# Splitting the shared load semaphore of the attention weights and biases into three, with finer waits and later value-bias loads

A Trainium2 kernel in raw Bass, reviewed for correctness before it was run.

## The reference

~~~python
import numpy as np
import jax
import jax.numpy as jnp
def _softmax(x, axis=-1):
    return jax.nn.softmax(x, axis=axis)
def _gelu(x):
    return jax.nn.gelu(x, approximate=True)
def _silu(x):
    return jax.nn.silu(x)
def _sigmoid(x):
    return jax.nn.sigmoid(x)
def _layernorm(x, axis=-1, eps=1e-05):
    m = jnp.mean(x, axis=axis, keepdims=True)
    v = jnp.var(x, axis=axis, keepdims=True)
    return (x - m) / jnp.sqrt(v + eps)
def _scatter_add(tgt, idx, src, axis=0):
    return tgt.at[idx].add(src)
def _segment_sum(src, seg, n):
    return jax.ops.segment_sum(src, seg, n)
kernel_name = 'mk_seq_preln_d1_jaxref_r4_7b5705'
def setup_inputs(seed: int=0):
    np.random.seed(seed)
    _w = jnp.asarray
    def _L0_attn_setup():
        import jax, jax.numpy as jnp
        import numpy as np
        D_MODEL = 512
        N_HEADS = 32
        N_KV_HEADS = 8
        D_K = D_MODEL // N_HEADS
        REPS = N_HEADS // N_KV_HEADS
        B, S = (2, 512)
        key = jax.random.key(seed)
        ks = jax.random.split(key, 6)
        sd = 1.0 / np.sqrt(D_MODEL)
        return {'x': jax.random.normal(ks[0], (B, S, D_MODEL), jnp.float32), 'Wq': jax.random.normal(ks[1], (D_MODEL, N_HEADS * D_K), jnp.float32) * sd, 'bq': jnp.zeros((N_HEADS * D_K,), jnp.float32), 'Wk': jax.random.normal(ks[2], (D_MODEL, N_KV_HEADS * D_K), jnp.float32) * sd, 'bk': jnp.zeros((N_KV_HEADS * D_K,), jnp.float32), 'Wv': jax.random.normal(ks[3], (D_MODEL, N_KV_HEADS * D_K), jnp.float32) * sd, 'bv': jnp.zeros((N_KV_HEADS * D_K,), jnp.float32), 'Wo': jax.random.normal(ks[4], (N_HEADS * D_K, D_MODEL), jnp.float32) * sd, 'bo': jnp.zeros((D_MODEL,), jnp.float32)}
    _L0_attn_in = _L0_attn_setup()
    def _L0_ffn_setup():
        import jax, jax.numpy as jnp
        import numpy as np
        NUM_EXPERTS_PER_TOK = 2
        key = jax.random.key(seed)
        k1, k2, k3, k4 = jax.random.split(key, 4)
        B, S, D, O, E = (4, 512, 512, 512, 8)
        x = jax.random.normal(k1, (B, S, D), dtype=jnp.float32)
        gate_w = jax.random.normal(k2, (E, D), dtype=jnp.float32) * (1.0 / np.sqrt(D))
        expert_w = jax.random.normal(k3, (E, O, D), dtype=jnp.float32) * (1.0 / np.sqrt(D))
        expert_b = jax.random.normal(k4, (E, O), dtype=jnp.float32) * 0.01
        return {'x': x, 'gate_w': gate_w, 'expert_w': expert_w, 'expert_b': expert_b}
    _L0_ffn_in = _L0_ffn_setup()
    _d = {'L0_attn_x': _L0_attn_in['x'], 'L0_attn_Wq': _L0_attn_in['Wq'], 'L0_attn_bq': _L0_attn_in['bq'], 'L0_attn_Wk': _L0_attn_in['Wk'], 'L0_attn_bk': _L0_attn_in['bk'], 'L0_attn_Wv': _L0_attn_in['Wv'], 'L0_attn_bv': _L0_attn_in['bv'], 'L0_attn_Wo': _L0_attn_in['Wo'], 'L0_attn_bo': _L0_attn_in['bo'], 'L0_ffn_gate_w': _L0_ffn_in['gate_w'], 'L0_ffn_expert_w': _L0_ffn_in['expert_w'], 'L0_ffn_expert_b': _L0_ffn_in['expert_b']}
    _x0 = _d['L0_attn_x']
    _d['L0_attn_x'] = jax.random.normal(jax.random.fold_in(jax.random.key(seed), 1), (1, 2048, 512), dtype=_x0.dtype)
    del _x0
    return _d
def reference(L0_attn_x, L0_attn_Wq, L0_attn_bq, L0_attn_Wk, L0_attn_bk, L0_attn_Wv, L0_attn_bv, L0_attn_Wo, L0_attn_bo, L0_ffn_gate_w, L0_ffn_expert_w, L0_ffn_expert_b):
    def _L0_attn_ref(x, Wq, bq, Wk, bk, Wv, bv, Wo, bo):
        import jax, jax.numpy as jnp
        import numpy as np
        D_MODEL = 512
        N_HEADS = 32
        N_KV_HEADS = 8
        D_K = D_MODEL // N_HEADS
        REPS = N_HEADS // N_KV_HEADS
        B, S = (2, 512)
        b, s, _ = x.shape
        Q = (x @ Wq + bq).reshape(b, s, N_HEADS, D_K).transpose(0, 2, 1, 3)
        K = (x @ Wk + bk).reshape(b, s, N_KV_HEADS, D_K).transpose(0, 2, 1, 3)
        V = (x @ Wv + bv).reshape(b, s, N_KV_HEADS, D_K).transpose(0, 2, 1, 3)
        K = jnp.repeat(K, REPS, axis=1)
        V = jnp.repeat(V, REPS, axis=1)
        scores = jnp.einsum('bhqd,bhkd->bhqk', Q, K) / jnp.sqrt(jnp.float32(D_K))
        attn = jax.nn.softmax(scores, axis=-1)
        out = jnp.einsum('bhqk,bhkd->bhqd', attn, V)
        out = out.transpose(0, 2, 1, 3).reshape(b, s, N_HEADS * D_K)
        return out @ Wo + bo
    def _L0_ffn_ref(x, gate_w, expert_w, expert_b):
        import jax, jax.numpy as jnp
        import numpy as np
        NUM_EXPERTS_PER_TOK = 2
        B, S, D = x.shape
        xf = x.reshape(B * S, D)
        gate_logits = xf @ gate_w.T
        top_vals, top_idx = jax.lax.top_k(gate_logits, NUM_EXPERTS_PER_TOK)
        w = jax.nn.softmax(top_vals.astype(jnp.float32), axis=-1).astype(x.dtype)
        y_all = jnp.einsum('td,eod->teo', xf, expert_w) + expert_b[None, :, :]
        y_sel = jnp.take_along_axis(y_all, top_idx[:, :, None], axis=1)
        out = jnp.sum(y_sel * w[:, :, None], axis=1)
        return out.reshape(B, S, -1)
    x = L0_attn_x
    x = x + _L0_attn_ref(_layernorm(x, axis=-1), L0_attn_Wq, L0_attn_bq, L0_attn_Wk, L0_attn_bk, L0_attn_Wv, L0_attn_bv, L0_attn_Wo, L0_attn_bo)
    x = x + _L0_ffn_ref(_layernorm(x, axis=-1), L0_ffn_gate_w, L0_ffn_expert_w, L0_ffn_expert_b)
    return x
_drawn_inputs = setup_inputs
def setup_inputs(seed=0):
    import zlib
    import numpy as np
    out = dict(_drawn_inputs(seed))
    spreads = {'L0_attn_bq': (0.0, 0.312),
     'L0_attn_bk': (0.0, 0.8),
     'L0_attn_bv': (0.0, 0.1),
     'L0_attn_bo': (0.0, 0.1)}
    factors = {'L0_ffn_expert_b': 8.0}
    for name, (base, spread) in spreads.items():
        noise = np.random.default_rng([zlib.crc32(name.encode()), seed]).standard_normal(out[name].shape)
        drawn = base * np.exp(spread * noise) if base else spread * noise
        out[name] = jnp.asarray(drawn.astype(out[name].dtype))
    for name, factor in factors.items():
        out[name] = (out[name] * factor).astype(out[name].dtype)
    return out
~~~

## The kernel before

This version passed the check below.

Parts that the change does not touch are left out, as marked.

~~~python
from contextlib import ExitStack
import concourse.bass as bass
from concourse import mybir
ALU = mybir.AluOpType
ACT = mybir.ActivationFunctionType
AX = mybir.AxisListType
F32 = mybir.dt.float32
BF16 = mybir.dt.bfloat16
U32 = mybir.dt.uint32
F32R = mybir.dt.float32r
P = 128
EPS = 1e-5
def preln_attention_moe(nc, x, Wq, bq, Wk, bk, Wv, bv, Wo, bo, gate_w, expert_w, expert_b, out):
    _, T, D = x.shape
    E = gate_w.shape[1]
    KVD = Wk.shape[1]
    DK = 16
    G = KVD // DK
    REP = D // KVD
    KD = D // P
    CH = 512
    NC = T // CH
    TT = CH // P
    NKT = T // P
    NKC = T // CH
    N = G * NC
    SCALE = DK ** -0.5
    CROW = 3 * DK
    ROWS = CROW + 2
    HALVES = (0, 64)
    NQD = NKD = 3 * len(HALVES)
    PROJ = [(0, 0)] + [(0, u) for u in range(1, 5)] + [(c, 0) for c in range(1, NC)]
    EARLY = len(PROJ)
    PROJ += [(c, u) for c in range(1, NC) for u in (1, 2, 4, 3)]
    LAST = len(PROJ) - 1
    PROJ_BANK = [u if p < EARLY else [0, 1, 6, 7][u - 1] for p, (c, u) in enumerate(PROJ)]
    SLOTS = 4
    KSLOTS = 4
    BEHIND = 2
    SPLIT, MAX_T = 9, 10
    PRING = 16
    UNITS = NKT * REP
    SBANKS = [0, 1, 7]
    RING = [("score", u) for u in range(UNITS)]
# ... lines 45 to 47 left out
    MUNITS = REP * TT * NKC // 2
    AHEAD = MUNITS - 2 * SPLIT
    def maximum_of(i, kt):
        return (i + 1, AHEAD + 2 * kt) if kt < SPLIT else (i + 2, 2 * (kt - SPLIT))
    NS = 2 * T // P + E - 1
    SR = 4
    PADS = E - 1
    NX = E * NKT + PADS
    FILL = 5
    TOK, FIRST, DIFF, RSTD, NMR, W = D, D + 1, D + 2, D + 4, D + 5, D + 6
    NO_TOKEN = 4.0 * T - 1.0
    EARLY_C = 2
    S1 = 2 * EARLY_C * TT - E + 1
    COUNTED = (EARLY_C - 1, NC - 1)
    TRING = 8
    S_EARLY = 2 * EARLY_C * TT + E - 1
    BLO = 32
    BROWS = BLO + E
    slots_x = nc.dram_tensor("slots_x", [NX * P, W], F32).ap()
    y_rows = nc.dram_tensor("y_rows", [2 * T, D], F32).ap()
    we_his = nc.dram_tensor("we_his", [E, KD, P, D], F32).ap()
    q_parts = nc.dram_tensor("q_parts", [2, D, T], F32).ap()
    k_parts = nc.dram_tensor("k_parts", [2, KVD, T], F32).ap()
    at_parts = nc.dram_tensor("at_parts", [2, D, T], F32).ap()
    sums_rec = nc.dram_tensor("sums_rec", [REP, CH], F32).ap()
# ... lines 73 to 75 left out
    with ExitStack() as ctx:
        def sb(name, shape, dt=F32):
            return ctx.enter_context(nc.sbuf_tensor(name, shape, dt))
        def in_turn(*turns):
            made = []
            for turn in turns:
                with ExitStack() as stack:
                    made.append([stack.enter_context(nc.sbuf_tensor(name, shape, dt)) for name, shape, dt in turn])
            return made
        def sem(name):
            return ctx.enter_context(nc.semaphore(name))
        bank = ctx.enter_context(nc.psum_tensor("bank", [P, 8, CH], F32))
# ... lines 88 to 92 left out
        ident = sb("ident", [P, P])
        bq_sb = sb("bq_sb", [P, KD])
        bk_sb = sb("bk_sb", [P, 1])
        bo_sb = sb("bo_sb", [P, D])
        ones = sb("ones", [P, P])
# ... lines 98 to 151 left out
        (shift, negated_sb), = in_turn([("shift", [REP * TT, 2, P], F32R), ("negated", [REP * TT, P], F32)])
        xg1 = sb("xg1", [P, D])
        negated = negated_sb[:, :]
        (xT, parts, qf), = in_turn(
            [("xT", [P, NC, KD, CH], F32), ("parts", [P, 5, 2, CH], F32R), ("qf", [P, 5, CH], F32)])
        with nc.sbuf_tensor("we_raw", [P, E, KD, D], F32) as we_raw:
            pass
        we_lo = sb("we_lo", [P, E, KD, D], F32R)
        (wo_raw, wo_hi), (wo_lo,) = in_turn(
            [("wo_raw", [P, KD, D], F32), ("wo_hi", [P, KD, D], F32R)],
            [("wo_lo", [P, KD, D], F32R)])
        xs = sb("xs", [P, SR, W])
        ys = sb("ys", [P, SR, D])
        (_, x_all), (_, q_st, arena_p, k_st, v_all) = in_turn(
            [("x_gap", [P, NKT * (W - D)], F32),
             ("x_all", [P, NKT, D], F32)],
            [("q_gap", [P, NKT * (W - D)], F32),
             ("q_st", [P, SLOTS, REP, CH], F32R),
             ("arena_p", [P, 8192], F32),
             ("k_st", [P, KSLOTS, T], F32R),
             ("v_all", [P, NKT, KVD], F32)])
        x2_all = sb("x2_all", [P, NKT, W])
        EA = 5
        (_, at_hi0, at_lo0, at_hi1, at_lo1), (we_hi, x2T_hi, x2T_lo) = in_turn(
            [("we_hi_early", [P, EA, KD, D], F32R),
             ("at_hi0", [P, KD, CH], F32R), ("at_lo0", [P, KD, CH], F32R), ("at_hi1", [P, KD, CH], F32R),
             ("at_lo1", [P, KD, CH], F32R)],
            [("we_hi", [P, E, KD, D], F32R), ("x2T_hi", [P, 2, KD, P], F32R), ("x2T_lo", [P, 2, KD, P], F32R)])
        lgT = o_acc
        at_hl = ((at_hi0, at_lo0), (at_hi1, at_lo1))
        v_flat = v_cur[:, :, :].rearrange("p n e -> p (n e)")
        xg = [pad_row[:, 0:CH], xg1[:, :]]
        xgT = [v_flat.rearrange("p (k s) -> p k s", k=KD), rec_b[:, :].rearrange("p (k s) -> p k s", k=KD)]
        fin = [(v_flat, pad_row[:, 0:D]), (rec_b[:, :], bo_sb[:, :]), (o_acc[:, :], scratch)]
        fin += [(xs[:, 0, 0:D], xs[:, 1, 0:D]), (xs[:, 2, 0:D], xs[:, 3, 0:D]),
                (ys[:, 0, :], ys[:, 1, :]), (ys[:, 2, :], ys[:, 3, :])]
        FIN = 3
        N_EARLY = EARLY_C * TT
        fin_place = [n % FIN for n in range(N_EARLY + FIN)] + [3, 4, 5, 6] + [N_EARLY % FIN]
        assert len(fin_place) == NKT
        def key_slot(g):
            return (g + 1) % KSLOTS
        xn = arena_p[:, 0:2048].rearrange("p (n d) -> p n d", d=D)
        wq_sb = arena_p[:, 4096:6144].rearrange("p (k n) -> p k n", k=KD)
        wk_sb = arena_p[:, 6144:6656].rearrange("p (k n) -> p k n", k=KD)
        wv_sb = arena_p[:, 6656:7168].rearrange("p (k n) -> p k n", k=KD)
        bv_sb = arena_p[:, 7168:7680].rearrange("p (t n) -> p t n", t=TT)
        probs = arena_p[:, :].rearrange("p (r s) -> p r s", r=PRING)
        x0_dma = [sem(f"x0_dma{t}") for t in range(TT)]
        x_dma = [sem(f"x_dma{c}") for c in range(NC)]
        x_ready = sem("x_ready")
        wa_dma = sem("wa_dma")
        wo_dma = sem("wo_dma")
        wc_dma = sem("wc_dma")
        consts = sem("consts")
        ident_ready = sem("ident_ready")
        eye_ready = sem("eye_ready")
        pool_step = sem("pool_step")
        mv_ready = sem("mv_ready")
        std_ready = sem("std_ready")
        xn_ready = sem("xn_ready")
        t_full = sem("t_full")
        t_evac = sem("t_evac")
        proj_full = sem("proj_full")
        proj_evac = sem("proj_evac")
        v_full = sem("v_full")
        v_evac = sem("v_evac")
        hi_ready = sem("hi_ready")
        parts_ready = sem("parts_ready")
        parts_stored = sem("parts_stored")
        step_n = sem("step_n")
        k0_dma = sem("k0_dma")
        kr_dma = sem("kr_dma")
        q_dma = sem("q_dma")
        s_full = sem("s_full")
        p_ready = sem("p_ready")
        pv_done = sem("pv_done")
        v_ready = sem("v_ready")
        m_full = sem("m_full")
        m_done = sem("m_done")
        maxq_ready = sem("maxq_ready")
        mT_full = sem("mT_full")
        neg_hi = sem("neg_hi")
        max_read = sem("max_read")
        neg_ready = sem("neg_ready")
        ones_ready = sem("ones_ready")
        step_m = sem("step_m")
        shift_dma = sem("shift_dma")
        o_ready = sem("o_ready")
        rec_ready = sem("rec_ready")
        o_dma = sem("o_dma")
        sums_dma = sem("sums_dma")
        rec_dma = sem("rec_dma")
        recb_dma = sem("recb_dma")
        o_norm = sem("o_norm")
        o_hi = sem("o_hi")
        o_lo = sem("o_lo")
        at_dma = [sem(f"at_dma{b}") for b in range(2)]
        xr_dma = sem("xr_dma")
        xb_ready = sem("xb_ready")
        tok_ready = sem("tok_ready")
        wo_split = sem("wo_split")
        eh_ready = sem("eh_ready")
# ... lines 255 to 305 left out
        B_MAX = ring_bank(("maxima", 0))
        HEAD, UNROLL = S1 + 1, TRING
        LAPS = (NS - HEAD) // UNROLL
        REST = HEAD + LAPS * UNROLL
# ... lines 310 to 328 left out
        def _(pool):
# ... lines 330 to 380 left out
            pool.wait_ge(parts_stored, 16 * len(PROJ))
            pool.dma_start(bo_sb[:, :], bo.partition_broadcast(P)).then_inc(wc_dma, 16)
            pool.wait_ge(consts, 6)
            pool.dma_start(wg_sb[:, :, 0:E], gate_w.rearrange("(k p) n -> p k n", p=P)).then_inc(wc_dma, 16)
# ... lines 385 to 391 left out
            def divide_outputs(i):
# ... lines 393 to 401 left out
                for h in range(REP):
                    pool.dma_start(rec_b[32 * h:32 * h + DK, :], sums_rec[h].partition_broadcast(DK)).then_inc(recb_dma, 16)
                pool.wait_ge(recb_dma, 16 * REP * i)
                pool.tensor_tensor(o_acc[:, :], o_acc[:, :], rec_b[:, :], ALU.mult).then_inc(o_norm, 1)
# ... lines 406 to 444 left out
                               pad_row[:, :].unsqueeze(1).to_broadcast([P, n, W])).then_inc(fill_dma, 16)
            shift_lo(1)
            for i in range(1, N):
                if i % NC == 0:
                    pool.wait_ge(pv_done, PRING // REP + NKT * i)
                    place_values(i // NC)
                divide_outputs(i)
                if FILL * (i - 1) < NX:
                    fill_rows(FILL * (i - 1))
                if i < N - 1:
                    shift_lo(i + 1)
                if i == 1:
                    split_weights(0, i)
                split_weights(i, i)
                if i % KD == KD // 2 and i // KD + 1 < E:
                    load_expert(i // KD + 1)
                if i >= N - NC + 1:
                    residual(i - (N - NC) - 1)
                    add_bias_o(i - (N - NC) - 1)
            residual(NC - 1)
            divide_outputs(N)
            add_bias_o(NC - 1)
            def scatter(n):
                for a in range(2):
                    pool.indirect_dma_start(slots_x, bass.IndirectOffsetOnAxis(ap=slot_i[:, a, n:n + 1], axis=0),
                                            x2_all[:, n, :], None).then_inc(sc_dma[n // TT], 16)
            def place_outputs(s):
                pool.wait_ge(meta_read, s + 1)
                pool.wait_ge(y_evac, SR + s + 1)
                pool.indirect_dma_start(y_rows, bass.IndirectOffsetOnAxis(ap=tok_i[:, s % TRING, :], axis=0),
                                        ys[:, s % SR, :], None, bounds_check=2 * T - 1,
                                        oob_is_err=False).then_inc(y_dma[s % SR], 16)
            pool.wait_ge(fill_dma, 16 * -(-NX // FILL))
            pool.wait_ge(tok_ready, NC)
            for c in range(NC - 1):
                pool.wait_ge(slots_ready, c + 1)
                for t in range(TT):
                    scatter(c * TT + t)
            pool.wait_ge(slots_ready, NC)
            for t in range(TT):
                place_outputs(t)
                scatter((NC - 1) * TT + t)
            for s in range(TT, NS):
                place_outputs(s)
        @block.sync
        def _(sp):
            for t in range(TT):
                sp.dma_start(x_all[:, t, :], x_t[:, t, :]).then_inc(x0_dma[t], 16)
            for t in range(TT):
                sp.wait_ge(x0_dma[t], 16)
                sp.sem_inc(x_ready, 1)
            sp.dma_start(bk_sb[:, :], bk).then_inc(wa_dma, 16)
            sp.dma_start(bq_sb[:, :], bq).then_inc(wa_dma, 16)
            for t in range(TT):
                sp.dma_start(bv_sb[:, t, :], bv.partition_broadcast(P)).then_inc(wa_dma, 16)
            sp.wait_ge(wa_dma, 16 * 9)
            for c in range(1, NC):
                sp.dma_start(x_all[:, c * TT:(c + 1) * TT, :], x_t[:, c * TT:(c + 1) * TT, :]).then_inc(x_dma[c], 16)
            for c in range(1, NC):
                sp.wait_ge(x_dma[c], 16)
                sp.sem_inc(x_ready, 1)
            def wait_first(s, value):
                sp.wait_ge(s, value)
                sp.sem_inc(sp_passed, 1)
            def store_parts(p):
                c, u = PROJ[p]
                sp.wait_ge(parts_ready, p + 1)
                dst = k_parts if u == 0 else q_parts[:, (u - 1) * P:u * P, :]
                sp.dma_start(dst[:, :, c * CH:(c + 1) * CH].rearrange("a p s -> p a s"),
                             parts[:, u, :, :].bitcast(F32)).then_inc(parts_stored, 16)
            def load_keys(g, done):
                src = [k_parts[a].rearrange("(g d) s -> g d s", d=DK)[g] for a in range(2)]
                for r in HALVES:
                    for row, a in ((0, 0), (DK, 0), (2 * DK, 1)):
                        sp.dma_start(k_st[r + row:r + row + DK, key_slot(g), :].bitcast(F32), src[a]).then_inc(done, 16)
            def load_queries(j):
                g, qc, slot = j // NC, j % NC, j % SLOTS
                src = [q_parts[a].rearrange("(f d) s -> d f s", d=DK)[:, g * REP:(g + 1) * REP, qc * CH:(qc + 1) * CH]
                       for a in range(2)]
                for r in HALVES:
                    for row, a in ((0, 0), (DK, 1), (2 * DK, 0)):
                        sp.dma_start(q_st[r + row:r + row + DK, slot, :, :].bitcast(F32), src[a]).then_inc(q_dma, 16)
                if j > 0:
                    sp.wait_ge(q_dma, 16 * NQD * (j + 1))
            def place_shift(j):
                sp.wait_ge(neg_ready, 1 + j + 1)
                for r in HALVES:
                    for a in range(2):
                        dst = q_st[r + CROW + a:r + CROW + a + 1, j % SLOTS, :, :].bitcast(F32)
                        sp.dma_start(dst.rearrange("o h (t q) -> o (h t) q", t=TT),
                                     shift[:, a, :].bitcast(F32)).then_inc(shift_dma, 16)
                sp.wait_ge(shift_dma, 1 + 64 * (j + 1))
            def load_attention(c):
                sp.wait_ge(o_dma, 16 * REP * (N - NC + c + 1))
                if c == 1:
                    sp.wait_ge(v_ready, G)
                elif c >= 2:
                    sp.wait_ge(wo_full, TT * (c - 1))
                for a in range(2):
                    sp.dma_start(at_hl[c % 2][a][:, :, :].bitcast(F32),
                                 at_parts[a].rearrange("(k p) t -> p k t", p=P)[:, :, c * CH:(c + 1) * CH]).then_inc(at_dma[c % 2], 16)
            for p in range(5):
                store_parts(p)
            sp.wait_ge(parts_stored, 16 * 5)
            load_queries(0)
            for p in range(5, EARLY):
                store_parts(p)
            sp.wait_ge(parts_stored, 16 * EARLY)
            load_keys(0, k0_dma)
            sp.wait_ge(q_dma, 16 * NQD)
# ... lines 555 to 598 left out
            load_attention(3)
            sp.wait_ge(be_zero, 1)
            for r in (0, BLO):
                sp.dma_start(be_raw[r:r + E, :], expert_b).then_inc(be_dma, 16)
            sp.wait_ge(wo_full, TT * (NC - 1))
            for e in range(EA, E - 1):
                load_hi(e)
            sp.wait_ge(wo_full, NKT)
            load_hi(E - 1)
            for c in range(EARLY_C):
                sp.wait_ge(sc_dma[c], 32 * TT)
            sp.wait_ge(list_ready, 1)
            for s in range(S1):
                load_slots(s)
            for c in range(EARLY_C, NC):
                sp.wait_ge(sc_dma[c], 32 * TT)
            sp.wait_ge(list_ready, 2)
            FIRST_BACK = S_EARLY + 8
            for s in range(S1, NS):
                load_slots(s)
                n = s - FIRST_BACK
                if n == 0:
                    for b in range(SR):
                        sp.wait_ge(y_dma[b], landed(b, S_EARLY))
                if 0 <= n < N_EARLY:
                    bring_back(n)
                if 0 <= n - 3:
                    store_tile(n - 3)
            for n in range(NS - FIRST_BACK, N_EARLY):
                bring_back(n)
                store_tile(n - 3)
            for n in range(N_EARLY - 3, N_EARLY):
                store_tile(n)
            for b in range(SR):
                sp.wait_ge(y_dma[b], landed(b, NS))
            sp.wait_ge(xt_full, NS)
            sp.wait_ge(meta_read, NS)
            for n in range(N_EARLY, NKT - 1):
                bring_back(n)
            store_tile(N_EARLY)
            bring_back(NKT - 1)
            for n in range(N_EARLY + 1, NKT):
                store_tile(n)
            sp.wait_ge(out_dma, 16 * NKT)
        @block.scalar
        def _(act):
            for s, n in ((t_evac, 2), (p_ready, 3)):
                act.sem_inc(s, n)
            act.wait_ge(consts, 1)
            act.activation(table_warm[:, 0:1], eps_sb[:, :], ACT.Sqrt)
            act.wait_ge(x_ready, 2)
            act.dma_start(wk_sb[:, :, :], Wk.rearrange("(k p) n -> p k n", p=P)).then_inc(wa_dma, 16)
            act.dma_start(wq_sb[:, :, :], Wq.rearrange("(k p) n -> p k n", p=P)).then_inc(wa_dma, 16)
            act.dma_start(wv_sb[:, :, :], Wv.rearrange("(k p) n -> p k n", p=P)).then_inc(wa_dma, 16)
            def deviation(c):
                act.wait_ge(mv_ready, c + 1)
                act.activation(std[:, :], mv[:, :, 1], ACT.Sqrt, bias=eps_sb[:, 0:1]).then_inc(std_ready, 1)
            def evacuate_transposes(c):
                for t in range(TT):
                    act.wait_ge(t_full, c * TT + t + 1)
                    act.activation(xT[:, c, :, t * P:(t + 1) * P],
                                   bank[:, 6 + t % 2, :].rearrange("p (k s) -> p k s", k=KD),
                                   ACT.Copy).then_inc(t_evac, 1)
            def evacuate_projection(p):
                u = PROJ[p][1]
                act.wait_ge(proj_full, p + 1)
                bias = bk_sb[:, 0:1] if u == 0 else bq_sb[:, u - 1:u]
                act.activation(qf[:, u, :], bank[:, PROJ_BANK[p], :], ACT.Identity, bias=bias).then_inc(proj_evac, 1)
                act.wait_ge(proj_evac, p + 1)
                act.activation(parts[:, u, 0, :], qf[:, u, :], ACT.Copy).then_inc(hi_ready, 1)
            deviation(0)
            evacuate_transposes(0)
            act.wait_ge(wa_dma, 16 * 9)
            deviation(1)
            for p in range(5):
                evacuate_projection(p)
            for c in range(1, NC):
                evacuate_transposes(c)
                if c < NC - 1:
                    deviation(c + 1)
                act.wait_ge(parts_stored, 16 * (4 + c))
                evacuate_projection(4 + c)
            for p in range(EARLY, LAST):
                if PROJ[p][1] == 1:
                    act.wait_ge(parts_stored, 16 * p)
                evacuate_projection(p)
                if p == EARLY + 3:
                    act.wait_ge(wo_dma, 16)
                    act.activation(wo_hi[:, :, :], wo_raw[:, :, :], ACT.Copy).then_inc(wo_split, 1)
                    act.activation(table_warm[:, 1:2], eps_sb[:, :], ACT.Exp)
            def copy_outputs(i):
                act.wait_ge(pv_done, PRING // REP + NKT * i)
                act.wait_ge(o_lo, 1 + i)
                act.activation(o_acc[:, :], bank[:, 6, :], ACT.Copy).then_inc(o_ready, 1)
            def negate_maxima(j):
                maxima = bank[0:REP * TT, B_MAX, 0:P]
                act.wait_ge(mT_full, j + 1)
                act.wait_ge(shift_dma, 1 + 64 * j)
                act.activation(shift[:, 0, :], maxima, ACT.Copy, scale=-1.0).then_inc(neg_hi, 1)
                act.wait_ge(neg_hi, j)
                act.activation(negated, maxima, ACT.Copy, scale=-1.0).then_inc(max_read, 1)
            def round_(i, last):
                first = isinstance(i, int) and i == 0
                for u in range(UNITS):
                    if first and u == REP + 2:
                        evacuate_projection(LAST)
                    if not first and u == REP * (BEHIND - 1) + 3:
                        copy_outputs(i)
                    if u == REP * (MAX_T + 1) and not last:
                        negate_maxima(i + 1)
                    act.wait_ge(s_full, UNITS * i + u + 1)
                    if u % REP == 0:
                        act.wait_ge(pv_done, NKT * i + u // REP + 1)
                    act.activation(probs[:, u % PRING, :], bank[:, ring_bank(("score", u)), :],
                                   ACT.Exp, scale=SCALE).then_inc(p_ready, 1)
            round_(0, False)
            with act.Fori(1, N - 1) as i:
                round_(i, False)
            round_(N - 1, True)
            copy_outputs(N)
            def hi(dst, src):
                return act.activation(dst, src, ACT.Copy)
            def gate_evac(g):
                act.wait_ge(gt_full, g + 1)
# ... lines 723 to 763 left out
            def output_evac(s):
                n, b = number(s), ring(s)
                act.wait_ge(y_full, n + 1)
                act.wait_ge(gate_ready, n + 1)
                if not first_pass(s):
                    act.wait_ge(y_dma[b], lap(s) * 16)
                act.activation(ys[:, b, :], bank[:, b, :], ACT.Identity, scale=gate[:, b, :]).then_inc(y_evac, 1)
            def slot_step(s):
                last = isinstance(s, int) and s >= NS - 2
                if not last and s != S1 - 2:
                    normalise_slots(later(s, 2))
                if s != NS - 1:
                    transposed_hi(later(s, 1))
                    difference_exp(later(s, 1))
                output_evac(s)
                if s == S1 - 2:
                    normalise_slots(S1)
            normalise_slots(0)
            normalise_slots(1)
            transposed_hi(0)
            difference_exp(0)
            for s in range(HEAD):
                slot_step(s)
            with act.Fori(0, LAPS) as m:
                for j in range(UNROLL):
                    slot_step((m, j))
            for s in range(REST, NS):
                slot_step(s)
        @block.tensor
        def _(pe):
            pe.wait_ge(ident_ready, 1)
            pe.wait_ge(consts, 6)
            def transpose_chunk(c):
                for t in range(TT):
                    pe.wait_ge(xn_ready, c * TT + t + 1)
                    pe.wait_ge(t_evac, c * TT + t + 1)
                    for k in range(KD):
                        mm = pe.transpose(bank[:, 6 + t % 2, k * P:(k + 1) * P], xn[:, t, k * P:(k + 1) * P], ident[:, :])
                    mm.then_inc(t_full, 1)
            def projection_step(p, k):
                c, u = PROJ[p]
                before_p = [q for q in range(p) if PROJ_BANK[q] == PROJ_BANK[p]]
                if k == 0 and before_p:
                    pe.wait_ge(proj_evac, before_p[-1] + 1)
                w = wk_sb[:, k, :] if u == 0 else wq_sb[:, k, (u - 1) * P:u * P]
                mm = pe.matmul(bank[:, PROJ_BANK[p], :], w, xT[:, c, k, :], start=(k == 0), stop=(k == KD - 1))
                if k == KD - 1:
                    mm.then_inc(proj_full, 1)
            for c in range(NC):
                transpose_chunk(c)
                if c == 0:
                    pe.wait_ge(wa_dma, 16 * 9)
                pe.wait_ge(t_evac, 2 + TT * (c + 1))
                for k in range(KD):
                    projection_step(0 if c == 0 else 4 + c, k)
                if c == 0:
                    for p in range(1, 5):
                        for k in range(KD):
                            projection_step(p, k)
            pe.wait_ge(proj_evac, 5)
            for c in range(NC):
                if c > 1:
                    pe.wait_ge(v_evac, c - 1)
                for t in range(TT):
                    for k in range(KD):
                        mm = pe.matmul(bank[:, 4 + c % 2, t * KVD:(t + 1) * KVD], xT[:, c, k, t * P:(t + 1) * P],
                                       wv_sb[:, k, :], start=(k == 0), stop=(k == KD - 1))
                mm.then_inc(v_full, 1)
            def max_half(j, m, q):
                h, qt, half = m // (2 * TT), m // 2 % TT, m % 2
                if q == 0:
                    pe.wait_ge(m_done, MUNITS * j + m + 1)
                r = HALVES[q]
                return pe.matmul(bank[:, 2 + 2 * (m % 2) + q, :], q_st[r:r + CROW, j % SLOTS, h, qt * P:(qt + 1) * P],
                                 k_st[r:r + CROW, key_slot(j // NC), (2 * half + q) * CH:(2 * half + q + 1) * CH],
                                 start=True, stop=True)
            def max_unit(j, m):
                max_half(j, m, 0)
                max_half(j, m, 1).then_inc(m_full, 1)
            def max_transpose(j):
                pe.wait_ge(maxq_ready, j + 1)
                pe.transpose(bank[0:REP * TT, B_MAX, 0:P], max_q[:, :], ident[:, :]).then_inc(mT_full, 1)
            def ring_bank_free(i, entry):
                r = RING.index(entry) - len(SBANKS)
                if RING[r][0] == "none":
                    r -= len(SBANKS)
                kind, u = RING[r]
                if r < 0:
                    pe.wait_ge(p_ready, UNITS * i + u - UNITS + len(SBANKS) + 1)
                elif kind == "score":
                    pe.wait_ge(p_ready, len(SBANKS) + UNITS * i + u + 1)
                else:
                    pe.wait_ge(max_read, min(i, N - 2) + 1)
            def score_unit(i, u):
                kt, h = u // REP, u % REP
                ring_bank_free(i, ("score", u))
                r = HALVES[h % 2]
                pe.matmul(bank[:, ring_bank(("score", u)), :], k_st[r:r + ROWS, key_slot(i // NC), kt * P:(kt + 1) * P],
                          q_st[r:r + ROWS, i % SLOTS, h, :], start=True, stop=True).then_inc(s_full, 1)
            def value_product(i, kt, part):
                if part == 0:
                    pe.wait_ge(p_ready, len(SBANKS) + UNITS * i + REP * (kt + 1))
                half = slice(part * CH // 2, (part + 1) * CH // 2)
                for h in range(REP):
                    mm = pe.matmul(bank[32 * h:32 * h + 32, 6, half], v_cur[:, kt, :],
                                   probs[:, (REP * kt + h) % PRING, half],
                                   start=(kt == 0 and part == 0), stop=(kt == NKT - 1 and part == 1),
                                   skip_group_check=True)
                if part == 1:
                    mm.then_inc(pv_done, 1)
            steps = [(p, k) for p in range(EARLY, LAST) for k in range(KD)]
            ALONE = 2
# ... lines 876 to 1043 left out
                slot_step(s)
            with pe.Fori(0, LAPS) as m:
                for j in range(UNROLL):
                    slot_step((m, j))
            for s in range(REST, NS):
                slot_step(s)
        @block.vector
        def _(dve):
            for s, n in ((pv_done, PRING // REP), (m_done, 2), (neg_ready, 1),
                         (shift_dma, 1), (o_lo, 2), (o_ready, 1), (x2_ready, 4),
                         (gt_evac, 2), (xt_evac, 2), (y_evac, SR)):
                dve.sem_inc(s, n)
            dve.memset(eps_sb[:, :], EPS).then_inc(consts, 1)
            dve.memset(v_cur[:, :, DK:2 * DK], 1.0).then_inc(consts, 1)
            dve.memset(pad_row[:, :], 0.0).then_inc(consts, 1)
            dve.memset(wg_sb[:, :, :], 0.0).then_inc(consts, 1)
            dve.wait_ge(consts, 4)
            dve.memset(pad_row[:, TOK:TOK + 1], NO_TOKEN).then_inc(consts, 1)
            dve.wait_ge(ident_ready, 1)
            dve.reduce_sum(quarters[:, :], ident[:, :].rearrange("p (k e) -> p e k", e=32), AX.X).then_inc(consts, 1)
            def chain(s, base):
                n = [0]
                def link(ins):
                    n[0] += 1
                    ins.then_inc(s, 1)
                    dve.wait_ge(s, base + n[0])
                    dve.sem_inc(dve_passed, 1)
                return link
            STEPS_N = TT * 2 + 1
            def normalise_chunk(c):
                link = chain(step_n, STEPS_N * c)
                for t in range(TT):
                    dve.wait_ge(x_ready, t + 1 if c == 0 else TT + c)
                    link(dve.bn_stats(stats[:, t, :], x_all[:, bass.ds(c * TT + t, 1), :].squeeze(1)))
                for t in range(TT):
                    link(dve.bn_aggr(mv[:, t, :], stats[:, t, :]))
                dve.sem_inc(mv_ready, 1)
                dve.wait_ge(std_ready, c + 1)
                link(dve.reciprocal(rstd[:, :], std[:, :]))
                if c > 0:
                    dve.wait_ge(t_full, TT * c)
                for t in range(TT):
                    dve.tensor_scalar(xn[:, t, :], x_all[:, bass.ds(c * TT + t, 1), :].squeeze(1), mv[:, t, 0:1],
                                      rstd[:, t:t + 1], ALU.subtract, ALU.mult).then_inc(xn_ready, 1)
            def evacuate_values(c):
                dve.wait_ge(v_full, c + 1)
                dve.tensor_tensor(v_all[:, c * TT:(c + 1) * TT, :], bank[:, 4 + c % 2, :].rearrange("p (t n) -> p t n", t=TT),
                                  bv_sb[:, :, :], ALU.add).then_inc(v_evac, 1)
            normalise_chunk(0)
            for c in range(1, NC):
                normalise_chunk(c)
            for c in range(NC):
                evacuate_values(c)
            def reduce_unit(j, m):
                dve.wait_ge(m_full, MUNITS * j + m + 1)
                dve.reduce_max(max_kc[:, m:m + 1], bank[:, 2 + 2 * (m % 2):4 + 2 * (m % 2), :].rearrange("p a s -> p (a s)"),
                               AX.X).then_inc(m_done, 1)
            def combine_max(j):
                dve.wait_ge(m_done, 2 + MUNITS * (j + 1))
                dve.reduce_max(max_q[:, :], max_kc[:, :].rearrange("p (r c) -> p r c", c=2),
                               AX.X).then_inc(maxq_ready, 1)
            def make_shift(j, part):
                maxima = bank[0:REP * TT, B_MAX, 0:P]
                if part == 0:
                    dve.wait_ge(mT_full, j + 1)
                    dve.tensor_scalar(shift[:, 0, :], maxima, -1.0, None, ALU.mult).then_inc(step_m, 1)
                else:
                    dve.wait_ge(step_m, j + 1)
                    dve.scalar_tensor_tensor(shift[:, 1, :], maxima, -1.0, shift[:, 0, :].bitcast(F32),
                                             ALU.mult, ALU.subtract).then_inc(neg_ready, 1)
            for m in range(MUNITS):
                reduce_unit(0, m)
            combine_max(0)
            dve.wait_ge(maxq_ready, 1)
            for m in range(AHEAD):
                reduce_unit(1, m)
                if 2 <= m < 4:
                    make_shift(0, m - 2)
            def reciprocal_sums(i):
                dve.wait_ge(sums_dma, 16 * REP * i)
                dve.reciprocal(sums[:, :], sums[:, :]).then_inc(rec_ready, 1)
            def round_(i):
                def i_is(n):
                    return isinstance(i, int) and i == n
                last = i_is(N - 1)
                for kt in range(NKT):
                    for half in range(2):
                        j, m = maximum_of(i, kt)
                        if not isinstance(i, int) or j < N:
                            reduce_unit(j, m + half)
                        if kt == 5 and half == 0 and not i_is(0):
                            reciprocal_sums(i)
                    if kt == SPLIT and last:
                        dve.wait_ge(wo_split, 1)
                        dve.tensor_tensor(wo_lo[:, :, :], wo_raw[:, :, :], wo_hi[:, :, :],
                                          ALU.subtract).then_inc(wlo_ready, 1)
                    if kt == SPLIT - 1 and not last:
                        combine_max(i + 1)
                        dve.wait_ge(maxq_ready, i + 2)
            round_(0)
            with dve.Fori(1, N - 2) as i:
                round_(i)
            round_(N - 2)
# ... lines 1147 to 1325 left out
            FIRST_ADD = S_EARLY + 6
# ... lines 1327 to 1338 left out
_INS = ["L0_attn_x", "L0_attn_Wq", "L0_attn_bq", "L0_attn_Wk", "L0_attn_bk", "L0_attn_Wv", "L0_attn_bv",
        "L0_attn_Wo", "L0_attn_bo", "L0_ffn_gate_w", "L0_ffn_expert_w", "L0_ffn_expert_b"]
def kernel(**inputs):
# ... lines 1342 to 1346 left out
    for name in _INS:
# ... lines 1348 to 1356 left out
        args.append(nc.dram_tensor(f"in_{name}", a.shape, mybir.dt.from_np(a.dtype), kind="ExternalInput").ap())
    out = nc.dram_tensor("out_y", arrays["in_L0_attn_x"].shape, F32, kind="ExternalOutput").ap()
# ... lines 1359 to 1362 left out
~~~

## The change

The nine loads of projection weights and biases used to share `wa_dma`, so the first K projection waited for all of them. The change gives K, Q and V their own semaphores, `wk_dma`, `wq_dma` and `wv_dma`. TensorE can then start the K projection, then the Q projections, then the values, each as its weights arrive, while ScalarE and VectorE wait for the biases they add. The four `bv_sb` loads move behind the loads of the later x chunks, which should start the attention front end sooner.

~~~diff
--- before.py
+++ after.py
@@ -199,9 +199,11 @@
         probs = arena_p[:, :].rearrange("p (r s) -> p r s", r=PRING)
         x0_dma = [sem(f"x0_dma{t}") for t in range(TT)]
         x_dma = [sem(f"x_dma{c}") for c in range(NC)]
         x_ready = sem("x_ready")
-        wa_dma = sem("wa_dma")
+        wk_dma = sem("wk_dma")
+        wq_dma = sem("wq_dma")
+        wv_dma = sem("wv_dma")
         wo_dma = sem("wo_dma")
         wc_dma = sem("wc_dma")
         consts = sem("consts")
         ident_ready = sem("ident_ready")
@@ -492,15 +494,16 @@
                 sp.dma_start(x_all[:, t, :], x_t[:, t, :]).then_inc(x0_dma[t], 16)
             for t in range(TT):
                 sp.wait_ge(x0_dma[t], 16)
                 sp.sem_inc(x_ready, 1)
-            sp.dma_start(bk_sb[:, :], bk).then_inc(wa_dma, 16)
-            sp.dma_start(bq_sb[:, :], bq).then_inc(wa_dma, 16)
-            for t in range(TT):
-                sp.dma_start(bv_sb[:, t, :], bv.partition_broadcast(P)).then_inc(wa_dma, 16)
-            sp.wait_ge(wa_dma, 16 * 9)
+            sp.dma_start(bk_sb[:, :], bk).then_inc(wk_dma, 16)
+            sp.dma_start(bq_sb[:, :], bq).then_inc(wq_dma, 16)
+            sp.wait_ge(wk_dma, 32)
+            sp.wait_ge(wq_dma, 32)
             for c in range(1, NC):
                 sp.dma_start(x_all[:, c * TT:(c + 1) * TT, :], x_t[:, c * TT:(c + 1) * TT, :]).then_inc(x_dma[c], 16)
+            for t in range(TT):
+                sp.dma_start(bv_sb[:, t, :], bv.partition_broadcast(P)).then_inc(wv_dma, 16)
             for c in range(1, NC):
                 sp.wait_ge(x_dma[c], 16)
                 sp.sem_inc(x_ready, 1)
             def wait_first(s, value):
@@ -646,11 +649,11 @@
                 act.sem_inc(s, n)
             act.wait_ge(consts, 1)
             act.activation(table_warm[:, 0:1], eps_sb[:, :], ACT.Sqrt)
             act.wait_ge(x_ready, 2)
-            act.dma_start(wk_sb[:, :, :], Wk.rearrange("(k p) n -> p k n", p=P)).then_inc(wa_dma, 16)
-            act.dma_start(wq_sb[:, :, :], Wq.rearrange("(k p) n -> p k n", p=P)).then_inc(wa_dma, 16)
-            act.dma_start(wv_sb[:, :, :], Wv.rearrange("(k p) n -> p k n", p=P)).then_inc(wa_dma, 16)
+            act.dma_start(wk_sb[:, :, :], Wk.rearrange("(k p) n -> p k n", p=P)).then_inc(wk_dma, 16)
+            act.dma_start(wq_sb[:, :, :], Wq.rearrange("(k p) n -> p k n", p=P)).then_inc(wq_dma, 16)
+            act.dma_start(wv_sb[:, :, :], Wv.rearrange("(k p) n -> p k n", p=P)).then_inc(wv_dma, 16)
             def deviation(c):
                 act.wait_ge(mv_ready, c + 1)
                 act.activation(std[:, :], mv[:, :, 1], ACT.Sqrt, bias=eps_sb[:, 0:1]).then_inc(std_ready, 1)
             def evacuate_transposes(c):
@@ -667,9 +670,10 @@
                 act.wait_ge(proj_evac, p + 1)
                 act.activation(parts[:, u, 0, :], qf[:, u, :], ACT.Copy).then_inc(hi_ready, 1)
             deviation(0)
             evacuate_transposes(0)
-            act.wait_ge(wa_dma, 16 * 9)
+            act.wait_ge(wk_dma, 32)
+            act.wait_ge(wq_dma, 32)
             deviation(1)
             for p in range(5):
                 evacuate_projection(p)
             for c in range(1, NC):
@@ -811,17 +815,19 @@
                     mm.then_inc(proj_full, 1)
             for c in range(NC):
                 transpose_chunk(c)
                 if c == 0:
-                    pe.wait_ge(wa_dma, 16 * 9)
+                    pe.wait_ge(wk_dma, 16)
                 pe.wait_ge(t_evac, 2 + TT * (c + 1))
                 for k in range(KD):
                     projection_step(0 if c == 0 else 4 + c, k)
                 if c == 0:
+                    pe.wait_ge(wq_dma, 16)
                     for p in range(1, 5):
                         for k in range(KD):
                             projection_step(p, k)
             pe.wait_ge(proj_evac, 5)
+            pe.wait_ge(wv_dma, 16)
             for c in range(NC):
                 if c > 1:
                     pe.wait_ge(v_evac, c - 1)
                 for t in range(TT):
@@ -1091,8 +1097,9 @@
                                   bv_sb[:, :, :], ALU.add).then_inc(v_evac, 1)
             normalise_chunk(0)
             for c in range(1, NC):
                 normalise_chunk(c)
+            dve.wait_ge(wv_dma, 16 * (1 + TT))
             for c in range(NC):
                 evacuate_values(c)
             def reduce_unit(j, m):
                 dve.wait_ge(m_full, MUNITS * j + m + 1)
~~~

## The check

The check is the build for the chip, then a run in the instruction-level simulator with its race detector on. The run must end, and the outputs must be finite and agree with the reference within bounds. The ways it can end:

A. it passes
B. a data race: two accesses to the same memory (SBUF, PSUM or DRAM) that nothing orders, a PSUM bank conflict among them
C. a semaphore race: a wait that different increments can meet, or an increment or clear that is not ordered with a wait and can change what the wait sees
D. deadlock or hang: instructions wait on each other for ever, whether the build finds the cycle, the simulator stops, or the run times out
E. NaN or inf turns up in an output or on the way
F. wrong values: finite, but they differ from the reference by more than the check allows
G. a read of memory that was never written or still holds another tile's data, or an access out of bounds
H. the build refuses the kernel: no space, an operand or instruction that the hardware rules do not allow, or a check of the builder such as low-precision accumulation
I. the chip stops the program with an error

## The review, before the run

Sizes: T = 2048, NC = 4, TT = 4, KD = 4, EARLY = 8.

**Increments per semaphore**
- `wk_dma` receives 16 from `bk_sb` (SP) and 16 from `wk_sb` (ScalarE queue), 32 in all.
- `wq_dma` receives 16 from `bq_sb` (SP) and 16 from `wq_sb` (ScalarE queue), 32 in all.
- `wv_dma` receives 4 × 16 from `bv_sb` (SP) and 16 from `wv_sb` (ScalarE queue), 80 in all.

**Waits for the full total**
- SP and ScalarE wait for 32 on `wk_dma` and on `wq_dma`. VectorE waits for `16 * (1 + TT)` = 80 on `wv_dma`.
- Only the complete set of increments can meet these, and none comes later. They are safe, and they cover the reads of `bk_sb`, `bq_sb` and `bv_sb`.

**TensorE waits: least trust**
- `pe.wait_ge(wk_dma, 16)` guards the matmuls that read `wk_sb`. Half of the total can come from `bk` alone, from `Wk` alone, or from a mixture of the two.
- The two loads are issued from different engines and nothing orders one after the other. ScalarE issues `Wk` after `x_ready` reaches 2; SP issues `bk` after its fourth x tile.
- `bk` is 512 bytes and `Wk` is 256 KiB, so the bias may finish first. Issuing `Wk` earlier does not guarantee that it lands earlier.
- The Trainium skill's DMA page ("DMA: Bandwidth & Descriptors") says a DMA's 16 is made of per-engine increments, and that two DMAs in flight on one semaphore can fill each other's count. A value of 16 here names no transfer.

**Is there another order for chunk 0?**
- Before this wait TensorE has passed `xn_ready` and `t_evac`. The next wait, `pe.wait_ge(t_evac, 2 + TT * (c + 1))`, asks for 6.
- `evacuate_transposes(0)` supplies that, and it precedes ScalarE's `act.wait_ge(wk_dma, 32)`. ScalarE's full wait therefore does not protect the first projection.
- SP's full wait gates only what SP issues after it, such as the x chunks from 1 on, through `x_ready`. It orders the later K projections, not `projection_step(0, k)`.
- The second DMA's increment is also unordered with TensorE's wait: it may come before or after.

**The same shape twice more**
- `pe.wait_ge(wq_dma, 16)` can be met by `bq` while the 1 MiB `Wq` is in flight. Projections 1 to 4 use fresh banks 1 to 4, so `before_p` is empty and no `proj_evac` wait intervenes.
- `pe.wait_ge(wv_dma, 16)` is one fifth of 80. Any `bv` load meets it. `proj_evac >= 5` says nothing about `Wv`.

**Which failure comes first**
- The race detector should object at the `wk_dma` wait, because different increments can satisfy it and a further one is not ordered with it. The old single wait for `16 * 9` had no such ambiguity.
- If only memory accesses were compared, the report would be a data race between the `Wk` DMA write and the PE read of `wk_sb`. If the bias really won, the matmul could read `wk_sb` before `Wk` has landed.

**Checked and found safe**
- Deadlock: ScalarE issues its weight loads after `x_ready` 2, which SP supplies before waiting on `wk_dma`. VectorE's wait needs only `bv` loads, which SP issues without a further circular wait.
- Moved `bv` loads: `bv_sb` is in `arena_p[7168:7680]`. `x_all` (32 KiB) shares its place with `q_st`, so the x loads and `bv` do not overlap.
- `bv_sb` reads: the 80 wait precedes `evacuate_values`. PSUM banks and evacuation order are unchanged.
- Build: operands and shapes are unchanged. Two more semaphores are needed, and every visible use of `wa_dma` is replaced.
- Numerics: the arithmetic is identical once the loads have landed.

**Repair:** wait for 32, 32 and 80 on TensorE, or give weights and biases separate semaphores so that 16 means the weight load.

Chances: A 5, B 11, C 78, D 1, E 1, F 1, G 2, H 1, I 0.

Forecast: C

## The result

The version failed with a semaphore race.

~~~text
SemaphoreRace: PE (I-4154) waits for semaphore $109 wk_dma >= 16, which can be met by Activation (I-2987) (incremented it to 16) and also by SP (I-1606) (incremented it to 32): on hardware the wait may pass after either.
~~~

## The repair

A later version passed the same check. Against the failing version:

~~~diff
--- before.py
+++ after.py
@@ -197,18 +197,20 @@
         wv_sb = arena_p[:, 6656:7168].rearrange("p (k n) -> p k n", k=KD)
         bv_sb = arena_p[:, 7168:7680].rearrange("p (t n) -> p t n", t=TT)
         probs = arena_p[:, :].rearrange("p (r s) -> p r s", r=PRING)
         x0_dma = [sem(f"x0_dma{t}") for t in range(TT)]
         x_dma = [sem(f"x_dma{c}") for c in range(NC)]
         x_ready = sem("x_ready")
         wk_dma = sem("wk_dma")
         wq_dma = sem("wq_dma")
         wv_dma = sem("wv_dma")
+        b_dma = sem("b_dma")
+        bv_dma = sem("bv_dma")
         wo_dma = sem("wo_dma")
         wc_dma = sem("wc_dma")
         consts = sem("consts")
         ident_ready = sem("ident_ready")
         eye_ready = sem("eye_ready")
         pool_step = sem("pool_step")
         mv_ready = sem("mv_ready")
         std_ready = sem("std_ready")
         xn_ready = sem("xn_ready")
@@ -489,26 +491,26 @@
             for s in range(TT, NS):
                 place_outputs(s)
         @block.sync
         def _(sp):
             for t in range(TT):
                 sp.dma_start(x_all[:, t, :], x_t[:, t, :]).then_inc(x0_dma[t], 16)
             for t in range(TT):
                 sp.wait_ge(x0_dma[t], 16)
                 sp.sem_inc(x_ready, 1)
-            sp.dma_start(bk_sb[:, :], bk).then_inc(wk_dma, 16)
-            sp.dma_start(bq_sb[:, :], bq).then_inc(wq_dma, 16)
-            sp.wait_ge(wk_dma, 32)
-            sp.wait_ge(wq_dma, 32)
+            sp.dma_start(bk_sb[:, :], bk).then_inc(b_dma, 16)
+            sp.dma_start(bq_sb[:, :], bq).then_inc(b_dma, 16)
+            sp.wait_ge(wk_dma, 16)
+            sp.wait_ge(wq_dma, 16)
             for c in range(1, NC):
                 sp.dma_start(x_all[:, c * TT:(c + 1) * TT, :], x_t[:, c * TT:(c + 1) * TT, :]).then_inc(x_dma[c], 16)
             for t in range(TT):
-                sp.dma_start(bv_sb[:, t, :], bv.partition_broadcast(P)).then_inc(wv_dma, 16)
+                sp.dma_start(bv_sb[:, t, :], bv.partition_broadcast(P)).then_inc(bv_dma, 16)
             for c in range(1, NC):
                 sp.wait_ge(x_dma[c], 16)
                 sp.sem_inc(x_ready, 1)
             def wait_first(s, value):
                 sp.wait_ge(s, value)
                 sp.sem_inc(sp_passed, 1)
             def store_parts(p):
                 c, u = PROJ[p]
                 sp.wait_ge(parts_ready, p + 1)
@@ -665,20 +667,19 @@
             def evacuate_projection(p):
                 u = PROJ[p][1]
                 act.wait_ge(proj_full, p + 1)
                 bias = bk_sb[:, 0:1] if u == 0 else bq_sb[:, u - 1:u]
                 act.activation(qf[:, u, :], bank[:, PROJ_BANK[p], :], ACT.Identity, bias=bias).then_inc(proj_evac, 1)
                 act.wait_ge(proj_evac, p + 1)
                 act.activation(parts[:, u, 0, :], qf[:, u, :], ACT.Copy).then_inc(hi_ready, 1)
             deviation(0)
             evacuate_transposes(0)
-            act.wait_ge(wk_dma, 32)
-            act.wait_ge(wq_dma, 32)
+            act.wait_ge(b_dma, 32)
             deviation(1)
             for p in range(5):
                 evacuate_projection(p)
             for c in range(1, NC):
                 evacuate_transposes(c)
                 if c < NC - 1:
                     deviation(c + 1)
                 act.wait_ge(parts_stored, 16 * (4 + c))
                 evacuate_projection(4 + c)
@@ -1092,19 +1093,19 @@
                     dve.tensor_scalar(xn[:, t, :], x_all[:, bass.ds(c * TT + t, 1), :].squeeze(1), mv[:, t, 0:1],
                                       rstd[:, t:t + 1], ALU.subtract, ALU.mult).then_inc(xn_ready, 1)
             def evacuate_values(c):
                 dve.wait_ge(v_full, c + 1)
                 dve.tensor_tensor(v_all[:, c * TT:(c + 1) * TT, :], bank[:, 4 + c % 2, :].rearrange("p (t n) -> p t n", t=TT),
                                   bv_sb[:, :, :], ALU.add).then_inc(v_evac, 1)
             normalise_chunk(0)
             for c in range(1, NC):
                 normalise_chunk(c)
-            dve.wait_ge(wv_dma, 16 * (1 + TT))
+            dve.wait_ge(bv_dma, 16 * TT)
             for c in range(NC):
                 evacuate_values(c)
             def reduce_unit(j, m):
                 dve.wait_ge(m_full, MUNITS * j + m + 1)
                 dve.reduce_max(max_kc[:, m:m + 1], bank[:, 2 + 2 * (m % 2):4 + 2 * (m % 2), :].rearrange("p a s -> p (a s)"),
                                AX.X).then_inc(m_done, 1)
             def combine_max(j):
                 dve.wait_ge(m_done, 2 + MUNITS * (j + 1))
                 dve.reduce_max(max_q[:, :], max_kc[:, :].rearrange("p (r c) -> p r c", c=2),
~~~

## Which parts matter

Each of these was run through the same check:

- only the part of the repair at lines 206 to 206 (from `wo_dma = sem("wo_dma")`) of the failing version: failed with a semaphore race, as before
- the repair without its part at lines 498 to 501 (from `sp.dma_start(bk_sb[:, :], bk).then_inc(wk_dma, 16)`) of the failing version: failed with a semaphore race, as before
- the repair without its part at lines 505 to 505 (from `sp.dma_start(bv_sb[:, t, :], bv.partition_broadcast(P)).then_inc(wv_dm`) of the failing version: failed with a semaphore race ("SemaphoreRace: PE (I-4267) waits for semaphore $111 wv_dma >= 16, which can be met by Activation (I-2989) (incremented it to 16) and also by SP (I-1616) (incremented it to 80): on hardware the wait may pass after either.")
- the repair without its part at lines 674 to 675 (from `act.wait_ge(wk_dma, 32)`) of the failing version: deadlocked ("DeadlockException: Deadlock detected! / simulate(): machine quiescent with 13 timeline(s) still parked — deadlock: /   core 0 I-1624: parked on SemWait { wait: SyncWait { sync_type: semaphore, id: 130, ant_name: Some("parts_ready"), wait_mode: sem_ge_imm, wait_value: Some(1), wait_reg: None }, receive_overhead_ns: 0 }")
- the repair without its part at lines 1101 to 1101 (from `dve.wait_ge(wv_dma, 16 * (1 + TT))`) of the failing version: deadlocked ("DeadlockException: Deadlock detected! / simulate(): machine quiescent with 55 timeline(s) still parked — deadlock: /   core 0 I-103: parked on SemWait { wait: SyncWait { sync_type: semaphore, id: 129, ant_name: Some("hi_ready"), wait_mode: sem_ge_imm, wait_value: Some(9), wait_reg: None }, receive_overhead_ns: 35 }")

## Why

**Cause.** Two loads from two issuing engines share one semaphore, and TensorE waits for half of their total.

- SP issues `sp.dma_start(bk_sb[:, :], bk).then_inc(wk_dma, 16)`.
- ScalarE issues the `wk_sb` load, also with `.then_inc(wk_dma, 16)`.
- The total is 32, and TensorE asks for `pe.wait_ge(wk_dma, 16)` before the first K projection reads `wk_sb`.

**How the message arises.** `wk_dma` has exactly one increment from each issuing engine, so the tool's "Activation (I-2987)" is the `Wk` load and "SP (I-1606)" is the `bk` load. In the simulated run the `Wk` load brought the semaphore to 16 and `bk` brought it to 32.

The wait was thus met by the intended transfer there. Nothing in the code forces that order, and a value of 16 would look the same had `bk` landed first.

No other wait separates the two for chunk 0. TensorE's next wait asks `t_evac` for 6. `evacuate_transposes(0)` supplies that before ScalarE reaches `act.wait_ge(wk_dma, 32)`. SP's wait for 32 holds back only what SP issues after it, from the later x loads on, and the first K projection needs none of that.

The previous version waited for `16 * 9` on `wa_dma`, the sum of all nine loads, which no partial set can reach.

**The repair.** `bk` and `bq` move to `b_dma`, and the `bv` loads move to `bv_dma`. Now `wk_dma`, `wq_dma` and `wv_dma` each have one contributor worth 16, so TensorE's three unchanged waits for 16 mean that the weight load has landed. ScalarE waits for 32 on `b_dma`, and VectorE waits for 64 on `bv_dma`. Both are full totals. This removes the ambiguity itself, so it is a cure.

**What the runs of parts show.**

- Declaring the semaphores (206) alone leaves the race. The declarations are needed but remove nothing.
- Without 498 to 501 the race remains, since `bk` still increments `wk_dma`.
- Without 505 the `wk_dma` report is gone, and the same fault appears at `wv_dma >= 16`, met by Activation at 16 and by SP at 80. The `wv_dma` wait was therefore a second instance.
- Without 674 to 675 the kernel deadlocks. In code order ScalarE's `act.wait_ge(wk_dma, 32)` stands before `evacuate_projection(0)`. `wk_dma` now ends at 16, so ScalarE stays there, and SP later parks at `parts_ready` 1.
- Without 1101 the kernel deadlocks too. VectorE's wait for 80 on `wv_dma` stands before `evacuate_values(0)`, and the total is now 16. TensorE's value loop waits for `v_evac` 1 at chunk 2, so the projections after the first eight do not follow. `hi_ready` stops at 8, and the parked wait asks for 9.

The last two parts are companions that match the new totals. The race is removed by 498 to 501 and 505. The change of SP's waits from 32 to 16 is in the first of these parts and was not run apart from it.

**Not settled.** No run printed a report for `wq_dma`. Its code has the same shape (`bq` and `Wq`, wait for 16), so the fault there is read from the code. Raising TensorE's waits to 32, 32 and 80 in place of the split is not run. Nor do the runs show what the outputs would have been had the check gone on.

## On a chip

It can do harm on a chip: if `bk` finishes first, or both loads contribute part of the 16, TensorE may multiply with `wk_sb` bytes that have not landed, giving wrong numbers and no error. This rests on the Trainium skill's page "DMA: Bandwidth & Descriptors", which says that two DMAs in flight on one semaphore can fill each other's count and reports stale reads from this on trn2. No chip run of this kernel is shown.

## The review in hindsight

The review was right. The step that decided it was counting the increments of each new semaphore and comparing them with TensorE's waits: "Half of the total can come from `bk` alone, from `Wk` alone, or from a mixture of the two." It then closed the escape routes by noting that ScalarE's full wait comes after `evacuate_transposes(0)` and that SP's does not order `projection_step(0, k)`. It named the same shape at `wq_dma` and `wv_dma`, and the run without line 505 confirmed the latter.

The suggestion that the small `bk` load may finish first was not what the simulator saw; there the `Wk` load came first. The argument did not depend on it, because either order makes the wait ambiguous.

There is a real slip. Under deadlock the review says "VectorE's wait needs only `bv` loads", though its own count of 80 includes 16 from `Wv`. The conclusion still holds, since ScalarE issues that load without waiting on any of the three semaphores.

The second repair it offered, separate semaphores for weights and biases, is the one that passed.

## What to carry to other kernels

When one load semaphore is split or its waits are made finer, list every increment of each new semaphore and compare the sum with every wait. A wait for less than the sum does not name a transfer while a load that it does not count can be in flight together with one that it counts; issuing them from one queue does not order their completion either. In that case give each load that is awaited alone its own semaphore, or wait for the full sum. When contributors move to another semaphore, change every wait on the old one to its new total in the same edit, and make each reader of the moved data wait on the new semaphore: two runs here deadlocked because an engine still waited for the old total.
